# A change to a kernel

A Trainium2 kernel in raw Bass. Each change is traced through the code before it is run; then its result is given, and at the end why.

## The inputs

From the reference program:

~~~python
kernel_name = 'mk_adaln_d1_jaxref_r8_59bf88'
~~~

The reference program's inputs, by name, type and shape:

~~~text
L0_attn_x: float32 [8, 256, 256]
L0_attn_w_qkv: float32 [6144, 256]
L0_attn_w_out: float32 [256, 2048]
L0_ffn_gate_w: float32 [8, 256]
L0_ffn_w1: float32 [8, 512, 256]
L0_ffn_w2: float32 [8, 256, 512]
L0_ffn_w3: float32 [8, 512, 256]
L0_c: float32 [8, 256]
L0_wmod: float32 [256, 1536]
~~~

## The kernel

This version passes the check below. Parts that the changes do not touch are left out, as marked.

~~~python
from contextlib import ExitStack
import concourse.bass as bass
from concourse import mybir
F32 = mybir.dt.float32
F16 = mybir.dt.float16
I32 = mybir.dt.int32
ALU = mybir.AluOpType
ACT = mybir.ActivationFunctionType
AX = mybir.AxisListType
P = 128
B, S, D = 8, 256, 256
H, DH = 16, 128
E, F = 8, 512
T = B * S
NT = T // P
TT = S // P
KT = D // P
NMOD = 6
EPS = 1e-5
GATE_FLOOR = 0.25
W_UP = 64.0
V_UP = 16.0
P_UP = 256.0
O_UP = 16.0
PASSES = ((0, 0), (0, 1), (1, 0))
HQ = 4
NG = H // HQ
FT = F // P
FW = 2 * KT * F + FT * D
FPART = FW // NG
NB = 2 * T // P + E - 1
XR = E * T
G_UP = 16.0
FAR = 3.0e38
JITTER = 0.02
M16_AT, EXP_AT, ROUTE_OPS, TABLE_OPS = 13, 14, 26, 24
CHAIN = {"first": 0, "second": 7, "both": 12, "kept": 15, "weights": 17, "rows": 22}
LATE = ["gate", "add", "statistics", "moments", "normalise", "shift", "transpose", "logits",
        "first", "second", "both", "kept", "weights", "rows", "scatter 0", "scatter 1"]
PREP = ["normalise", "transpose", "modulate", "low half"]
TABLE = 24 + E * NT + 2 * NB * E
WCOLS = H * 3 * KT * DH
WALL = WCOLS + H * D
NCH = 16
CH = WALL // NCH
STAGES = 4
SOON = 3
# ... lines 48 to 52 left out
def build(nc, x, c, wmod, rope, wall, gate_w, fw, table, out, mscr, wscr, xrows, yrows):
    with ExitStack() as ctx:
        def sb(name, shape, dt=F32):
            return ctx.enter_context(nc.sbuf_tensor(name, shape, dt))
        def bank(name):
            return ctx.enter_context(nc.psum_tensor(name, [P, 512], F32))
        def sem(name):
            return ctx.enter_context(nc.semaphore(name))
# ... lines 61 to 70 left out
        xs = sb("xs", [P, NT, D])
        stage = sb("stage", [P, STAGES, CH])
# ... lines 73 to 79 left out
        g_abs = sb("g_abs", [B, 2 * D])
        m_row = sb("m_row", [B, 4, D])
        mB = sb("mB", [P, 4, D])
        held = sb("held", [P, 1])
        zeros = sb("zeros", [P, 512])
        stats = sb("stats", [P, NT, 6])
        mv = sb("mv", [P, NT, 2])
        rstd = sb("rstd", [P, NT])
        half_neg = sb("half_neg", [P, NT])
        z = sb("z", [P, TT, D])
        hmod = sb("hmod", [P, KT, S])
        h2 = sb("h2", [P, TT, D])
        h2T = sb("h2T", [P, KT, S])
        gw_sb = sb("gw_sb", [P, KT * E])
        ident = sb("ident", [P, P])
        qkc = sb("qkc", [P, 2, 512])
        rot = sb("rot", [P, 2, 512])
# ... lines 97 to 104 left out
        table_sb = sb("table_sb", [P, TABLE])
        tri16 = sb("tri16", [P, P], F16)
        ones16 = sb("ones16", [P, P], F16)
        lg = sb("lg", [P, 2, TT, E])
        hit = sb("hit", [P, TT, E])
        best = sb("best", [P, TT])
        top = sb("top", [P, 2, TT])
        sel = sb("sel", [P, 2, NT, E])
        absl = sb("absl", [P, 2, TT, E])
        diff = sb("diff", [P, 2, TT, E])
        keep = sb("keep", [P, 2, TT, E])
        ediff = sb("ediff", [P, 2, TT, E])
        psum_ = sb("psum_", [P, 2, TT])
        wts = sb("wts", [P, 2, NT])
        m16 = sb("m16", [P, TT, E], F16)
        base = sb("base", [P, E])
        row = sb("row", [P, TT, E])
        srow = sb("srow", [P, 2, TT, E])
        slot = sb("slot", [P, 2, NT])
        slot_i = sb("slot_i", [P, 2, TT], I32)
        cnt = sb("cnt", [P, E])
        over = sb("over", [P, E, NT])
        ends = sb("ends", [P, 2, E])
        shift = sb("shift", [P, E])
        moved = sb("moved", [P, 2 * NT, E])
        ypos = sb("ypos", [P, 2, NT])
        ypos_i = sb("ypos_i", [P, 2, NT], I32)
        bcmp = sb("bcmp", [P, NB, E])
        bexp = sb("bexp", [P, NB])
        brow = sb("brow", [P, NB])
        btab = sb("btab", [P, 2, NB], I32)
        xg = sb("xg", [P, 2, D])
        xT = sb("xT", [P, 2, 2, KT, P], F16)
        th = sb("th", [P, F])
        ua = sb("ua", [P, F])
        gg = sb("gg", [P, F])
        gT = sb("gT", [P, 2, FT, P], F16)
        y_sb = sb("y_sb", [P, 2, D])
        yg = stage[:, 0:2, :].rearrange("p a (j n) -> p (a j) n", n=D) \
            .rearrange("p (r j) n -> p r j n", j=2)
        gbB = stage[:, 2:4, :].rearrange("p a (j n) -> p (a j) n", n=D)
        t_first = table_sb[:, 0:TT * E].rearrange("p (t e) -> p t e", e=E)
        t_base = table_sb[:, 16:24]
        t_thr = table_sb[:, 24:24 + E * NT].rearrange("p (e k) -> p e k", k=NT)
        o = 24 + E * NT
        t_blk = table_sb[:, o:o + NB * E].rearrange("p (k e) -> p k e", e=E)
        t_exp = table_sb[:, o + NB * E:o + 2 * NB * E].rearrange("p (k e) -> p k e", e=E)
        b_qk, b_v, b_t, b_pt, b_s, b_pv, b_acc, b_ln = (
            bank(n) for n in ("b_qk", "b_v", "b_t", "b_pt", "b_s", "b_pv", "b_acc", "b_ln"))
        b_a = (b_qk, b_v)
        x_in, x_rest_in, small_in, w_in = sem("x_in"), sem("x_rest_in"), sem("small_in"), [sem(f"w_in{i}") for i in range(STAGES)]
# ... lines 156 to 175 left out
        scattered, bt, btab_done = sem("scattered"), sem("bt"), sem("btab_done")
        xg_in = [sem(f"xg_in{i}") for i in range(2)]
        y_st = [sem(f"y_st{i}") for i in range(2)]
        xt_mm, a_mm, gt_mm, b_mm, y_mm = (sem(n) for n in ("xt_mm", "a_mm", "gt_mm", "b_mm", "y_mm"))
        x_hi, tanhed, g_hi, y_out = (sem(n) for n in ("x_hi", "tanhed", "g_hi", "y_out"))
        x_lo, u_done, g_lo, gg_done = (sem(n) for n in ("x_lo", "u_done", "g_lo", "gg_done"))
        yg_in = [sem(f"yg_in{i}") for i in range(4)]
        gb_in, fin, fin_done, stored = sem("gb_in"), sem("fin"), sem("fin_done"), sem("stored")
        block = ctx.enter_context(nc.Block())
        def batch_steps(n, step, late, prep, first=None):
            for g in range(NG):
                for j in range(HQ):
                    if first:
                        first(g * HQ + j)
                    step(n * H + (g * HQ + j), j, n, g * HQ + j, g)
                    if late:
                        late(n - 1, LATE[g * HQ + j])
                    if prep and g * HQ + j < len(PREP):
                        prep(n + 1, PREP[g * HQ + j])
        def run_heads(step, late, prep, first, eng):
            for piece in PREP:
                prep(0, piece)
            for i in range(-HQ, 0):
                first(i)
                step(i, i % HQ, 0, i, 0)
            batch_steps(0, step, None, prep, first)
            with eng.Fori(1, B - 1) as n:
                batch_steps(n, step, late, prep)
            batch_steps(B - 1, step, late, None)
            for piece in ["project"] + LATE:
                late(B - 1, piece)
# ... lines 207 to 221 left out
        def wait(eng, s, value):
            if not (isinstance(value, int) and value <= 0):
                eng.wait_ge(s, value)
        def all_blocks(step, eng):
            for k in range(-2, 2):
                step(k, k % 2, (k - k % 2) // 2)
            with eng.Fori(1, (NB - 5) // 2) as r:
                for j in range(2):
                    step(r * 2 + j, j, r)
            for k in range((NB - 5) // 2 * 2, NB):
                step(k, k % 2, k // 2)
        def has(k, ahead):
            return not isinstance(k, int) or 0 <= k + ahead < NB
        @block.sync
        def _(sp):
            xt = x.rearrange("(t p) n -> p t n", p=P)
            sp.dma_start(xs[:, 0:TT, :], xt[:, 0:TT, :]).then_inc(x_in, 16)
            for k in range(STAGES):
                sp.dma_start(stage[:, k, :], wall[:, k * CH:(k + 1) * CH]).then_inc(w_in[k], 16)
            sp.dma_start(xs[:, TT:NT, :], xt[:, TT:NT, :]).then_inc(x_rest_in, 16)
            for k in range(STAGES, NCH):
                sp.wait_ge(w_lo, k + 1 - STAGES)
                sp.dma_start(stage[:, k % STAGES, :], wall[:, k * CH:(k + 1) * CH]) \
                    .then_inc(w_in[k % STAGES], 16)
                if k == NCH // 2:
                    sp.wait_ge(g_done, 3)
                    sp.dma_start(mscr, m_row[:, :, :].rearrange("b k n -> b (k n)")).then_inc(g_out, 16)
            sp.wait_ge(w_lo, NCH - STAGES + 1)
            sp.dma_start(stage[:, 0, 0:FPART], fw[0, :, 0:FPART]).then_inc(fw_in, 16)
            sp.wait_ge(g_out, 16)
            sp.dma_start(mB[:, :, :], mscr[0:1, :].partition_broadcast(P)).then_inc(m_in, 16)
            def part_out(b, g):
                sp.wait_ge(fw_lo, b * NG + (g + 1))
                dst = wscr[b, :, :, g * FPART:(g + 1) * FPART] if isinstance(b, int) else \
                    wscr[bass.ds(b, 1), :, :, g * FPART:(g + 1) * FPART].squeeze(0)
                sp.dma_start(dst, split16[:, :, :]).then_inc(fw_out, 16)
            def part_in(b, g):
                src = fw[b, :, g * FPART:(g + 1) * FPART] if isinstance(b, int) else \
                    fw[bass.ds(b, 1), :, g * FPART:(g + 1) * FPART].squeeze(0)
                sp.dma_start(stage[:, 0, 0:FPART], src).then_inc(fw_in, 16)
            def next_part(b, g):
                part_out(b, g)
                if isinstance(g, int) and g + 1 < NG:
                    part_in(b, g + 1)
                elif not isinstance(b, int):
                    part_in(b + 1, 0)
            next_part(0, 0)
            next_part(0, 1)
            with sp.Fori(1, B) as b:
                next_part(b - 1, 2)
                next_part(b - 1, 3)
                next_part(b, 0)
                next_part(b, 1)
                sp.wait_ge(h2_done, b * 2)
                sp.dma_start(mB[:, :, :], mscr[bass.ds(b, 1), :].partition_broadcast(P)).then_inc(m_in, 16)
            next_part(B - 1, 2)
            next_part(B - 1, 3)
            sp.wait_ge(fw_out, 16 * B * NG)
            sp.wait_ge(v_mm, B * H)
            sp.wait_ge(qk_mm, B * H)
            for e in range(E):
                if e * 2 * FW + 2 * FW > cuts[2]:
                    sp.wait_ge(o_mm, B)
                sp.dma_start(arena[:, e * 2 * FW:(e + 1) * 2 * FW],
                             wscr[e].rearrange("p a n -> p (a n)")).then_inc(w_ffn, 16)
                sp.wait_ge(w_ffn, 16 * (e + 1))
            sp.dma_start(gbB, mscr[:, D:2 * D].unsqueeze(0).partition_broadcast(P)).then_inc(gb_in, 16)
            for b in range(B):
                sp.wait_ge(fin_done, (b + 1) * TT)
                sp.dma_start(out[b].rearrange("(t p) n -> p t n", p=P), xs[:, b * TT:(b + 1) * TT, :]) \
                    .then_inc(stored, 16)
            sp.wait_ge(stored, 16 * B)
        @block.gpsimd
        def _(pool):
            pool.memset(ident[:, :], 0.0).then_inc(consts, 1)
            pool.memset(tri16[:, :], 1.0).then_inc(consts, 1)
            pool.memset(half_neg[:, :], -0.5).then_inc(consts, 1)
            pool.memset(zeros[:, :], 0.0).then_inc(consts, 1)
            pool.memset(ones16[:, :], 1.0).then_inc(consts, 1)
            pool.wait_ge(consts, 5)
            pool.affine_select(out=ident[:, :], in_=ident[:, :], compare_op=ALU.not_equal, fill=1.0,
                               base=0, pattern=[[-1, P]], channel_multiplier=1).then_inc(consts, 1)
            pool.affine_select(out=tri16[:, :], in_=tri16[:, :], compare_op=ALU.is_gt, fill=0.0,
                               base=0, pattern=[[1, P]], channel_multiplier=-1).then_inc(consts, 1)
            pool.wait_ge(ln_mv, TT + 1)
            pool.tensor_tensor(rstd[:, 0:TT], mv[:, 0:TT, 1], half_neg[:, 0:TT], ALU.pow).then_inc(ln_rstd, 1)
            pool.wait_ge(rope_in, 16)
            def first(i):
                if i == 0:
                    pool.wait_ge(ln_mv, NT + 2)
                    pool.tensor_tensor(rstd[:, TT:NT], mv[:, TT:NT, 1], half_neg[:, TT:NT], ALU.pow) \
                        .then_inc(ln_rstd, 1)
                if i // 4 == 1:
                    q, n = i % 4, XR // P * D // 4
                    xflat = xrows.rearrange("(p r) n -> p (r n)", p=P)
                    pool.dma_start(xflat[:, q * n:(q + 1) * n].rearrange("p (r n) -> p r n", n=512),
                                   zeros[:, :].unsqueeze(1).to_broadcast([P, n // 512, 512])) \
                        .then_inc(scattered, 16)
            def prep(b, piece):
                if piece == "low half":
                    pool.wait_ge(ln_mod, b * KT + KT)
                    pool.tensor_tensor(hT[:, 1, bass.ds(b, 1), :, :].squeeze(1), hmod[:, :, :],
                                       hT[:, 0, bass.ds(b, 1), :, :].squeeze(1), ALU.subtract) \
                        .then_inc(ln_lo, 1)
# ... lines 326 to 340 left out
            def late(b, piece):
                if piece == "moments":
                    pool.wait_ge(l2_mv, (b + 1) * (TT + 1))
                    pool.tensor_tensor(rstd[:, 0:TT], mv[:, 0:TT, 1], half_neg[:, 0:TT], ALU.pow) \
                        .then_inc(l2_rstd, 1)
                if piece == "normalise":
                    pool.wait_ge(scattered, (b + 1) * 64)
                    pool.wait_ge(l2_z, (b + 1) * TT)
                    pool.wait_ge(m_in, (b + 1) * 16)
                    pool.tensor_tensor(h2[:, :, :], z[:, :, :], mB[:, 2:3, :].to_broadcast([P, TT, D]),
                                       ALU.mult).then_inc(h2_done, 1)
                if piece == "shift":
                    pool.wait_ge(h2_done, b * 2 + 1)
                    pool.tensor_tensor(h2[:, :, :], h2[:, :, :], mB[:, 3:4, :].to_broadcast([P, TT, D]),
                                       ALU.add).then_inc(h2_done, 1)
                if piece == "scatter 0":
                    pool.wait_ge(rt, (b + 1) * ROUTE_OPS)
                    pool.tensor_tensor(held[:, :], half_neg[:, 0:1], half_neg[:, 1:2], ALU.mult)
                if piece in ("scatter 0", "scatter 1"):
                    q = int(piece[-1])
                    for t in range(TT):
                        pool.indirect_dma_start(
                            xrows, bass.IndirectOffsetOnAxis(ap=slot_i[:, q, t:t + 1], axis=0),
                            h2[:, t, :], None).then_inc(scattered, 16)
            run_heads(step, late, prep, first, pool)
            def put(k, j, r):
                if has(k, 0):
                    pool.wait_ge(y_out, k + 1)
                    pool.dma_start(yrows[bass.ds(k * P, P), :], y_sb[:, j, :]).then_inc(y_st[j], 16)
            all_blocks(put, pool)
            for j in range(2):
                pool.wait_ge(y_st[j], 16 * ((NB + 1 - j) // 2))
            pool.wait_ge(bt, TABLE_OPS)
            def gather(t, k):
                for q in range(2):
                    pool.indirect_dma_start(
                        yg[:, k, q, :], None, yrows,
                        bass.IndirectOffsetOnAxis(ap=ypos_i[:, q, t:t + 1], axis=0)) \
                        .then_inc(yg_in[k], 16)
            for k in range(4):
                gather(k, k)
            for t in range(4, NT):
                pool.wait_ge(fin_done, t - 3)
                gather(t, t % 4)
        @block.scalar
        def _(act):
            act.dma_start(c_sb[:, :], c).then_inc(c_in, 16)
            act.dma_start(wmod_sb, wmod).then_inc(wmod_in, 16)
            act.dma_start(rope_sb[:, :, :], rope).then_inc(rope_in, 16)
            act.dma_start(gw_sb[:, :], gate_w).then_inc(small_in, 16)
            act.dma_start(table_sb[:, :], table).then_inc(small_in, 16)
            act.wait_ge(c_in, 16)
            act.activation(c_tanh[:, :], c_sb[:, :], ACT.Tanh, scale=0.5).then_inc(c_t, 1)
            def first(i):
                for n in chunks_before(i):
                    act.wait_ge(w_in[n % STAGES], n // STAGES * 16 + 16)
                    act.activation(weights_chunk(0, n), stage[:, n % STAGES, :], ACT.Copy, scale=W_UP) \
                        .then_inc(w_hi, 1)
            def prep(b, piece):
                if piece == "transpose":
                    act.wait_ge(mod_done, 2)
                    act.wait_ge(ln_t, b + 1)
                    for kt in range(KT):
                        act.activation(hT[:, 0, bass.ds(b, 1), kt, :].squeeze(1), b_ln[:, kt * S:(kt + 1) * S],
                                       ACT.Identity, bias=modT[:, kt, bass.ds(b, 1)],
                                       scale=modT[:, KT + kt, bass.ds(b, 1)]).then_inc(ln_hi, 1)
# ... lines 407 to 444 left out
            def late(b, piece):
# ... lines 446 to 449 left out
                if piece == "kept":
                    act.wait_ge(rt, b * ROUTE_OPS + EXP_AT)
                    act.activation(ediff[:, :, :, :], diff[:, :, :, :], ACT.Exp).then_inc(rt_exp, 1)
            run_heads(step, late, prep, first, act)
            act.wait_ge(btab_done, 1)
            act.wait_ge(scattered, (B + 1) * 64)
            def get(k, slot):
                start = act.value_load(btab[0:1, 1, bass.ds(k, 1)], min_val=0, max_val=XR - P)
                act.dma_start(xg[:, slot, :], xrows[bass.ds(start, P), :]).then_inc(xg_in[slot], 16)
            get(0, 0)
            get(1, 1)
            def ffn(k, j, r):
                if has(k, 2):
                    act.wait_ge(xt_mm, k + 3)
                    wait(act, b_mm, k + 1)
                    act.activation(xT[:, j, 0, :, :], b_t[:, 0:D].rearrange("p (k s) -> p k s", k=KT),
                                   ACT.Copy).then_inc(x_hi, 1)
                if has(k, 4):
                    get(k + 4, j)
                if has(k, 0):
                    act.wait_ge(gt_mm, k + 1)
                    wait(act, y_mm, k)
                    act.activation(gT[:, 0, :, :], b_pt[:, :].rearrange("p (k s) -> p k s", k=FT), ACT.Copy,
                                   scale=G_UP / (2 * W_UP * W_UP)).then_inc(g_hi, 1)
# ... lines 474 to 478 left out
                if has(k, 0):
                    act.wait_ge(y_mm, k + 1)
                    wait(act, y_st[j], r * 16)
                    act.activation(y_sb[:, j, :], b_pv[:, 0:D], ACT.Copy).then_inc(y_out, 1)
            all_blocks(ffn, act)
        @block.vector
        def _(dve):
            def low_half(out, full, scale, hi):
                return dve.scalar_tensor_tensor(out=out, in0=full, scalar=scale, in1=hi,
                                                op0=ALU.mult, op1=ALU.subtract)
# ... lines 489 to 533 left out
            def first(i):
# ... lines 535 to 538 left out
                if i == -2:
# ... lines 540 to 549 left out
                    dve.scalar_tensor_tensor(out=m_row[:, 0:2, :], in0=g_sign[:, :].rearrange("b (k n) -> b k n", k=2),
                                             scalar=-unit, in1=g_abs[:, :].rearrange("b (k n) -> b k n", k=2),
                                             op0=ALU.add, op1=ALU.mult).then_inc(g_done, 1)
                    dve.tensor_scalar(m_row[:, 2, :], b_pv[0:B, 0:D], 1.0, None, ALU.add).then_inc(g_done, 1)
                    dve.tensor_copy(m_row[:, 3, :], b_pv[0:B, D:2 * D]).then_inc(g_done, 1)
                if i == -1:
                    dve.wait_ge(small_in, 32)
                    dve.tensor_copy(base[:, :], t_base)
                    dve.wait_ge(x_rest_in, 16)
                    statistics(TT, NT)
# ... lines 560 to 599 left out
            def late(b, piece):
                tiles = bass.ds(b * TT, TT)
                done = [CHAIN.get(piece, 0)]
                def link(ins):
                    done[0] += 1
                    ins.then_inc(rt, 1)
                    dve.wait_ge(rt, b * ROUTE_OPS + done[0])
# ... lines 607 to 631 left out
                                          ALU.subtract, ALU.mult).then_inc(l2_z, 1)
                if piece == "first":
                    dve.wait_ge(logit_mm, b + 1)
                    link(dve.tensor_copy(lg[:, 0, :, :], b_ln[:, 0:TT * E].rearrange("p (t e) -> p t e", e=E)))
                if piece in ("first", "second"):
                    q = ("first", "second").index(piece)
                    link(dve.tensor_reduce(top[:, q, :], lg[:, q, :, :], AX.X, ALU.max))
                    link(dve.tensor_tensor(hit[:, :, :], lg[:, q, :, :],
                                           top[:, q, :].unsqueeze(2).to_broadcast([P, TT, E]), ALU.is_equal))
                    link(dve.tensor_tensor(hit[:, :, :], hit[:, :, :], t_first, ALU.mult))
                    link(dve.tensor_reduce(best[:, :], hit[:, :, :], AX.X, ALU.max))
                    link(dve.tensor_tensor(sel[:, q, tiles, :], hit[:, :, :],
                                           best[:, :].unsqueeze(2).to_broadcast([P, TT, E]), ALU.is_equal))
                if piece == "first":
                    link(dve.scalar_tensor_tensor(out=lg[:, 1, :, :], in0=sel[:, 0, tiles, :], scalar=-FAR,
                                                  in1=lg[:, 0, :, :], op0=ALU.mult, op1=ALU.add))
                topb = top[:, :, :].unsqueeze(3).to_broadcast([P, 2, TT, E])
                if piece == "both":
                    link(dve.tensor_tensor(m16[:, :, :], sel[:, 0, tiles, :], sel[:, 1, tiles, :], ALU.add))
                    assert done[0] == M16_AT
                    link(dve.tensor_tensor(diff[:, :, :, :], lg[:, :, :, :], topb, ALU.subtract))
                    assert done[0] == EXP_AT
# ... lines 654 to 668 left out
                    link(dve.tensor_tensor(base[:, :], base[:, :], ranks[:, TT, :], ALU.add))
                if piece == "rows":
                    for q in range(2):
                        link(dve.tensor_tensor(srow[:, q, :, :], sel[:, q, tiles, :], row[:, :, :], ALU.mult))
                    link(dve.tensor_reduce(slot[:, :, tiles], srow[:, :, :, :], AX.X, ALU.add))
                    link(dve.tensor_scalar(slot_i[:, :, :], slot[:, :, tiles], 1.0, None, ALU.mult))
                    assert done[0] == ROUTE_OPS
            run_heads(step, late, prep, first, dve)
            steps = [0]
            def link(ins):
                steps[0] += 1
                ins.then_inc(bt, 1)
                dve.wait_ge(bt, steps[0])
            def over_blocks(v):
                return v.unsqueeze(1).to_broadcast([P, NB, E])
            link(dve.tensor_tensor(cnt[:, :], base[:, :], t_base, ALU.subtract))
            link(dve.tensor_tensor(over[:, :, :], cnt[:, :].unsqueeze(2).to_broadcast([P, E, NT]), t_thr,
                                   ALU.is_gt))
            link(dve.tensor_reduce(cnt[:, :], over[:, :, :], AX.X, ALU.add))
# ... lines 688 to 702 left out
            link(dve.tensor_reduce(brow[:, :], bcmp[:, :, :], AX.X, ALU.add))
            link(dve.scalar_tensor_tensor(out=brow[:, :], in0=t_blk[:, :, 0], scalar=float(P), in1=brow[:, :],
                                          op0=ALU.mult, op1=ALU.subtract))
            link(dve.tensor_scalar(btab[:, 1, :], brow[:, :], float(XR - P), None, ALU.min))
            dve.tensor_copy(btab[:, 0, :], bexp[:, :]).then_inc(btab_done, 1)
            link(dve.tensor_tensor(moved[:, :, :], sel[:, :, :, :].rearrange("p a t e -> p (a t) e"),
                                   shift[:, :].unsqueeze(1).to_broadcast([P, 2 * NT, E]), ALU.mult))
            link(dve.tensor_reduce(ypos[:, :, :].rearrange("p a t -> p (a t)"), moved[:, :, :], AX.X, ALU.add))
            link(dve.tensor_tensor(ypos[:, :, :], ypos[:, :, :], slot[:, :, :], ALU.add))
            link(dve.tensor_copy(ypos_i[:, :, :], ypos[:, :, :]))
            assert steps[0] == TABLE_OPS
            def ffn(k, j, r):
                if has(k, 2):
                    dve.wait_ge(x_hi, k + 3)
                    low_half(xT[:, j, 1, :, :], b_t[:, 0:D].rearrange("p (k s) -> p k s", k=KT), 1.0,
                             xT[:, j, 0, :, :]).then_inc(x_lo, 1)
                if has(k, 0):
                    dve.wait_ge(g_hi, k + 1)
                    low_half(gT[:, 1, :, :], b_pt[:, :].rearrange("p (k s) -> p k s", k=FT),
                             G_UP / (2 * W_UP * W_UP), gT[:, 0, :, :]).then_inc(g_lo, 1)
                if has(k, 1):
# ... lines 724 to 729 left out
                    dve.wait_ge(b_mm, k + 2)
                    dve.tensor_tensor(gg[:, :], ua[:, :], b_s[:, :], ALU.mult).then_inc(gg_done, 1)
            all_blocks(ffn, dve)
            dve.wait_ge(gb_in, 16)
            with dve.Fori(0, NT // 4) as r:
                for k in range(4):
                    t = r * 4 + k
                    tile = bass.ds(t, 1)
                    dve.wait_ge(yg_in[k], r * 32 + 32)
                    dve.tensor_scalar(yg[:, k, 0, :], yg[:, k, 0, :], wts[:, 0, tile], None, ALU.mult) \
                        .then_inc(fin, 1)
                    dve.wait_ge(fin, r * 12 + (3 * k + 1))
                    dve.scalar_tensor_tensor(out=yg[:, k, 0, :], in0=yg[:, k, 1, :], scalar=wts[:, 1, tile],
                                             in1=yg[:, k, 0, :], op0=ALU.mult, op1=ALU.add).then_inc(fin, 1)
                    dve.wait_ge(fin, r * 12 + (3 * k + 2))
                    dve.tensor_tensor(yg[:, k, 0, :], yg[:, k, 0, :],
                                      gbB[:, bass.ds(r * 2 + k // 2, 1), :].squeeze(1), ALU.mult).then_inc(fin, 1)
                    dve.wait_ge(fin, r * 12 + (3 * k + 3))
                    dve.tensor_tensor(xs[:, tile, :].squeeze(1), xs[:, tile, :].squeeze(1), yg[:, k, 0, :],
                                      ALU.add).then_inc(fin_done, 1)
        @block.tensor
        def _(pe):
            pe.wait_ge(c_s, 2)
# ... lines 753 to 759 left out
            def first(i):
# ... lines 761 to 766 left out
                                              stop=(kt == KT - 1))
                    m.then_inc(g_mm, 1)
                if i == 0:
                    pe.wait_ge(small_in, 32)
                if i <= HQ:
                    heads = -(-(i + HQ + 1) * 3 * KT * DH // CH)
                    pe.wait_ge(w_lo, heads if i < 1 else WCOLS // CH + 1 if i < HQ else NCH)
            def prep(b, piece):
                if piece == "transpose":
                    pe.wait_ge(ln_z, b * TT + TT)
                    for kt in range(KT):
                        for t in range(TT):
                            m = pe.transpose(b_ln[:, kt * S + t * P:kt * S + (t + 1) * P],
                                             hmod[:, t, kt * P:(kt + 1) * P], ident[:, :])
                    m.then_inc(ln_t, 1)
# ... lines 782 to 922 left out
def kernel(**inputs):
# ... lines 924 to 946 left out
    w2 = a["L0_ffn_w2"].reshape(E, D, FT, P).transpose(0, 3, 2, 1).reshape(E, P, FT * D)
    fw = np.concatenate([w1, w3, w2], axis=2)
    e, blk = np.arange(E), np.arange(NB)
    table = np.concatenate([np.tile(E - e, TT), e * T, np.tile(P * np.arange(NT), E),
                            np.repeat(blk, E), np.tile(e, NB)]).astype(np.float32)
    table = np.tile(table, (P, 1))
    assert table.shape == (P, TABLE)
    data = {"in_x": x, "in_c": c, "in_wmod": wmod, "in_rope": rope, "in_wall": wall,
            "in_gate_w": gate_w, "in_fw": fw, "in_table": table}
    data = {k: np.ascontiguousarray(t) for k, t in data.items()}
    nc = bacc.Bacc("TRN2", target_bir_lowering=False, num_devices=1)
    aps = [nc.dram_tensor(k, t.shape, F32, kind="ExternalInput").ap() for k, t in data.items()]
    out = nc.dram_tensor("out_x", (B, S, D), F32, kind="ExternalOutput").ap()
    scratch = [nc.dram_tensor(k, shape, dt, kind="Internal").ap() for k, shape, dt in (
        ("mod_rows", (B, 4 * D), F32), ("ffn_halves", (E, P, 2, FW), F16),
        ("expert_rows", (XR, D), F32), ("result_rows", (NB * P, D), F32))]
    build(nc, *aps, out, *scratch)
    r = run(nc, [data], core_ids=[0])
    return r.results[0]["out_x"]
~~~

## The check

Each version is built for the chip and then run in the instruction-level simulator with its race detector on. The run must end, and the outputs must be finite and agree with the reference within bounds. A version can fail by a data race, a semaphore race, a deadlock, NaN or inf, wrong values, a read of memory that it has not written, or a refusal by the build. The simulator fills memory that was never written with NaN and refuses most reads of bytes that still belong to an earlier tile. The race detector takes semaphore waits and drains, with what follows from them, as order. Queue order serves between TensorE's matmuls and transposes, except in the row-tile case below; on another engine it does not order a compute instruction's write after an earlier compute instruction's read, whatever the distance. It also counts as data races, when nothing orders them, two engines on one PSUM bank and 32-partition quadrant, reads included; two matmuls from different row tiles of one tiling mode into one bank and quadrant; and two Pool instructions in which different Q7 cores both read or both write the same 16 partitions, the cores being counted from each operand's start partition. A wait on an engine's compute instruction covers its earlier compute instructions. Most reads of SBUF or PSUM bytes last written under another tensor's name are refused, padding included.

## Change 1, to the kernel above

~~~diff
--- before.py
+++ after.py
@@ -29,16 +29,17 @@
 FW = 2 * KT * F + FT * D
 FPART = FW // NG
 NB = 2 * T // P + E - 1
-XR = E * T
+XS = T + P
+XW = D + 2
 G_UP = 16.0
 FAR = 3.0e38
 JITTER = 0.02
-M16_AT, EXP_AT, ROUTE_OPS, TABLE_OPS = 13, 14, 26, 24
+M16_AT, EXP_AT, ROUTE_OPS, TABLE_OPS = 13, 14, 26, 21
 CHAIN = {"first": 0, "second": 7, "both": 12, "kept": 15, "weights": 17, "rows": 22}
 LATE = ["gate", "add", "statistics", "moments", "normalise", "shift", "transpose", "logits",
         "first", "second", "both", "kept", "weights", "rows", "scatter 0", "scatter 1"]
 PREP = ["normalise", "transpose", "modulate", "low half"]
-TABLE = 24 + E * NT + 2 * NB * E
+TABLE = 24 + E * NT + 2 * NB * E + NT
 WCOLS = H * 3 * KT * DH
 WALL = WCOLS + H * D
 NCH = 16
@@ -80,15 +81,15 @@
         g_abs = sb("g_abs", [B, 2 * D])
         m_row = sb("m_row", [B, 4, D])
         mB = sb("mB", [P, 4, D])
-        held = sb("held", [P, 1])
-        zeros = sb("zeros", [P, 512])
+        held = sb("held", [P, 2])
+        zeros = sb("zeros", [P, XW])
         stats = sb("stats", [P, NT, 6])
         mv = sb("mv", [P, NT, 2])
         rstd = sb("rstd", [P, NT])
         half_neg = sb("half_neg", [P, NT])
         z = sb("z", [P, TT, D])
         hmod = sb("hmod", [P, KT, S])
-        h2 = sb("h2", [P, TT, D])
+        h2 = sb("h2", [P, TT, XW])
         h2T = sb("h2T", [P, KT, S])
         gw_sb = sb("gw_sb", [P, KT * E])
         ident = sb("ident", [P, P])
@@ -107,9 +108,9 @@
         ones16 = sb("ones16", [P, P], F16)
         lg = sb("lg", [P, 2, TT, E])
         hit = sb("hit", [P, TT, E])
-        best = sb("best", [P, TT])
+        second = sb("second", [P, TT])
         top = sb("top", [P, 2, TT])
-        sel = sb("sel", [P, 2, NT, E])
+        sel = sb("sel", [P, 2, TT, E])
         absl = sb("absl", [P, 2, TT, E])
         diff = sb("diff", [P, 2, TT, E])
         keep = sb("keep", [P, 2, TT, E])
@@ -120,28 +121,30 @@
         base = sb("base", [P, E])
         row = sb("row", [P, TT, E])
         srow = sb("srow", [P, 2, TT, E])
-        slot = sb("slot", [P, 2, NT])
+        slot = sb("slot", [P, 2, TT])
         slot_i = sb("slot_i", [P, 2, TT], I32)
         cnt = sb("cnt", [P, E])
         over = sb("over", [P, E, NT])
         ends = sb("ends", [P, 2, E])
         shift = sb("shift", [P, E])
-        moved = sb("moved", [P, 2 * NT, E])
-        ypos = sb("ypos", [P, 2, NT])
-        ypos_i = sb("ypos_i", [P, 2, NT], I32)
+        free_i = sb("free_i", [P, E], I32)
         bcmp = sb("bcmp", [P, NB, E])
         bexp = sb("bexp", [P, NB])
         brow = sb("brow", [P, NB])
+        bfirst = sb("bfirst", [P, NB])
+        code = sb("code", [P, NB])
+        code_i = sb("code_i", [P, 2], I32)
         btab = sb("btab", [P, 2, NB], I32)
-        xg = sb("xg", [P, 2, D])
+        xg = sb("xg", [P, 2, XW])
         xT = sb("xT", [P, 2, 2, KT, P], F16)
         th = sb("th", [P, F])
         ua = sb("ua", [P, F])
         gg = sb("gg", [P, F])
         gT = sb("gT", [P, 2, FT, P], F16)
         y_sb = sb("y_sb", [P, 2, D])
-        yg = stage[:, 0:2, :].rearrange("p a (j n) -> p (a j) n", n=D) \
-            .rearrange("p (r j) n -> p r j n", j=2)
+        yg = [t.rearrange("p (q t n) -> p q t n", q=2, t=TT) for t in (
+            stage[:, 0, :], stage[:, 1, :], qkc[:, :, :].rearrange("p a n -> p (a n)"),
+            rot[:, :, :].rearrange("p a n -> p (a n)"))]
         gbB = stage[:, 2:4, :].rearrange("p a (j n) -> p (a j) n", n=D)
         t_first = table_sb[:, 0:TT * E].rearrange("p (t e) -> p t e", e=E)
         t_base = table_sb[:, 16:24]
@@ -149,6 +152,7 @@
         o = 24 + E * NT
         t_blk = table_sb[:, o:o + NB * E].rearrange("p (k e) -> p k e", e=E)
         t_exp = table_sb[:, o + NB * E:o + 2 * NB * E].rearrange("p (k e) -> p k e", e=E)
+        t_token = table_sb[:, o + 2 * NB * E:TABLE]
         b_qk, b_v, b_t, b_pt, b_s, b_pv, b_acc, b_ln = (
             bank(n) for n in ("b_qk", "b_v", "b_t", "b_pt", "b_s", "b_pv", "b_acc", "b_ln"))
         b_a = (b_qk, b_v)
@@ -179,8 +183,12 @@
         xt_mm, a_mm, gt_mm, b_mm, y_mm = (sem(n) for n in ("xt_mm", "a_mm", "gt_mm", "b_mm", "y_mm"))
         x_hi, tanhed, g_hi, y_out = (sem(n) for n in ("x_hi", "tanhed", "g_hi", "y_out"))
         x_lo, u_done, g_lo, gg_done = (sem(n) for n in ("x_lo", "u_done", "g_lo", "gg_done"))
+        tails, tails_zero, coding, coded, code_out, held_done = (
+            sem(n) for n in ("tails", "tails_zero", "coding", "coded", "code_out", "held_done"))
         yg_in = [sem(f"yg_in{i}") for i in range(4)]
-        gb_in, fin, fin_done, stored = sem("gb_in"), sem("fin"), sem("fin_done"), sem("stored")
+        gb_in, stored = sem("gb_in"), sem("stored")
+        fin_first, fin_both, fin_gated, fin_done = (
+            sem(n) for n in ("fin_first", "fin_both", "fin_gated", "fin_done"))
         block = ctx.enter_context(nc.Block())
         def batch_steps(n, step, late, prep, first=None):
             for g in range(NG):
@@ -286,10 +294,21 @@
                              wscr[e].rearrange("p a n -> p (a n)")).then_inc(w_ffn, 16)
                 sp.wait_ge(w_ffn, 16 * (e + 1))
             sp.dma_start(gbB, mscr[:, D:2 * D].unsqueeze(0).partition_broadcast(P)).then_inc(gb_in, 16)
+            for j in range(2):
+                sp.wait_ge(y_st[j], 16 * ((NB + 1 - j) // 2))
+            results = yrows.rearrange("(q r) n -> r q n", q=2)
+            def fetch(b):
+                for t in range(TT):
+                    row = 1 + b * S + t * P
+                    sp.dma_start(yg[b % 4][:, :, t, :], results[row:row + P]).then_inc(yg_in[b % 4], 16)
+            for b in range(4):
+                fetch(b)
             for b in range(B):
-                sp.wait_ge(fin_done, (b + 1) * TT)
+                sp.wait_ge(fin_done, b + 1)
                 sp.dma_start(out[b].rearrange("(t p) n -> p t n", p=P), xs[:, b * TT:(b + 1) * TT, :]) \
                     .then_inc(stored, 16)
+                if b + 4 < B:
+                    fetch(b + 4)
             sp.wait_ge(stored, 16 * B)
         @block.gpsimd
         def _(pool):
@@ -298,6 +317,7 @@
             pool.memset(half_neg[:, :], -0.5).then_inc(consts, 1)
             pool.memset(zeros[:, :], 0.0).then_inc(consts, 1)
             pool.memset(ones16[:, :], 1.0).then_inc(consts, 1)
+            pool.dma_start(table_sb[:, :], table).then_inc(scattered, 16)
             pool.wait_ge(consts, 5)
             pool.affine_select(out=ident[:, :], in_=ident[:, :], compare_op=ALU.not_equal, fill=1.0,
                                base=0, pattern=[[-1, P]], channel_multiplier=1).then_inc(consts, 1)
@@ -311,12 +331,6 @@
                     pool.wait_ge(ln_mv, NT + 2)
                     pool.tensor_tensor(rstd[:, TT:NT], mv[:, TT:NT, 1], half_neg[:, TT:NT], ALU.pow) \
                         .then_inc(ln_rstd, 1)
-                if i // 4 == 1:
-                    q, n = i % 4, XR // P * D // 4
-                    xflat = xrows.rearrange("(p r) n -> p (r n)", p=P)
-                    pool.dma_start(xflat[:, q * n:(q + 1) * n].rearrange("p (r n) -> p r n", n=512),
-                                   zeros[:, :].unsqueeze(1).to_broadcast([P, n // 512, 512])) \
-                        .then_inc(scattered, 16)
             def prep(b, piece):
                 if piece == "low half":
                     pool.wait_ge(ln_mod, b * KT + KT)
@@ -344,18 +358,18 @@
                     pool.tensor_tensor(rstd[:, 0:TT], mv[:, 0:TT, 1], half_neg[:, 0:TT], ALU.pow) \
                         .then_inc(l2_rstd, 1)
                 if piece == "normalise":
-                    pool.wait_ge(scattered, (b + 1) * 64)
+                    pool.wait_ge(scattered, b * 64 + 16)
                     pool.wait_ge(l2_z, (b + 1) * TT)
                     pool.wait_ge(m_in, (b + 1) * 16)
-                    pool.tensor_tensor(h2[:, :, :], z[:, :, :], mB[:, 2:3, :].to_broadcast([P, TT, D]),
+                    pool.tensor_tensor(h2[:, :, 0:D], z[:, :, :], mB[:, 2:3, :].to_broadcast([P, TT, D]),
                                        ALU.mult).then_inc(h2_done, 1)
                 if piece == "shift":
                     pool.wait_ge(h2_done, b * 2 + 1)
-                    pool.tensor_tensor(h2[:, :, :], h2[:, :, :], mB[:, 3:4, :].to_broadcast([P, TT, D]),
+                    pool.tensor_tensor(h2[:, :, 0:D], h2[:, :, 0:D], mB[:, 3:4, :].to_broadcast([P, TT, D]),
                                        ALU.add).then_inc(h2_done, 1)
                 if piece == "scatter 0":
                     pool.wait_ge(rt, (b + 1) * ROUTE_OPS)
-                    pool.tensor_tensor(held[:, :], half_neg[:, 0:1], half_neg[:, 1:2], ALU.mult)
+                    pool.tensor_tensor(held[:, 0:1], half_neg[:, 0:1], half_neg[:, 1:2], ALU.mult)
                 if piece in ("scatter 0", "scatter 1"):
                     q = int(piece[-1])
                     for t in range(TT):
@@ -365,30 +379,27 @@
             run_heads(step, late, prep, first, pool)
             def put(k, j, r):
                 if has(k, 0):
+                    wait(pool, held_done, k)
                     pool.wait_ge(y_out, k + 1)
-                    pool.dma_start(yrows[bass.ds(k * P, P), :], y_sb[:, j, :]).then_inc(y_st[j], 16)
+                    pool.wait_ge(code_out, k + 1)
+                    pool.tensor_tensor(held[:, 1:2], half_neg[:, 0:1], half_neg[:, 1:2], ALU.mult) \
+                        .then_inc(held_done, 1)
+                    pool.indirect_dma_start(
+                        yrows, bass.IndirectOffsetOnAxis(ap=code_i[:, j:j + 1], axis=0),
+                        y_sb[:, j, :], None).then_inc(y_st[j], 16)
             all_blocks(put, pool)
-            for j in range(2):
-                pool.wait_ge(y_st[j], 16 * ((NB + 1 - j) // 2))
-            pool.wait_ge(bt, TABLE_OPS)
-            def gather(t, k):
-                for q in range(2):
-                    pool.indirect_dma_start(
-                        yg[:, k, q, :], None, yrows,
-                        bass.IndirectOffsetOnAxis(ap=ypos_i[:, q, t:t + 1], axis=0)) \
-                        .then_inc(yg_in[k], 16)
-            for k in range(4):
-                gather(k, k)
-            for t in range(4, NT):
-                pool.wait_ge(fin_done, t - 3)
-                gather(t, t % 4)
+            for b in range(B):
+                y = yg[b % 4][:, 1, :, :]
+                pool.wait_ge(gb_in, 16)
+                pool.wait_ge(fin_both, (b + 1) * TT)
+                pool.tensor_tensor(y, y, gbB[:, b:b + 1, :].to_broadcast([P, TT, D]), ALU.mult) \
+                    .then_inc(fin_gated, 1)
         @block.scalar
         def _(act):
             act.dma_start(c_sb[:, :], c).then_inc(c_in, 16)
             act.dma_start(wmod_sb, wmod).then_inc(wmod_in, 16)
             act.dma_start(rope_sb[:, :, :], rope).then_inc(rope_in, 16)
             act.dma_start(gw_sb[:, :], gate_w).then_inc(small_in, 16)
-            act.dma_start(table_sb[:, :], table).then_inc(small_in, 16)
             act.wait_ge(c_in, 16)
             act.activation(c_tanh[:, :], c_sb[:, :], ACT.Tanh, scale=0.5).then_inc(c_t, 1)
             def first(i):
@@ -451,10 +462,15 @@
                     act.wait_ge(rt, b * ROUTE_OPS + EXP_AT)
                     act.activation(ediff[:, :, :, :], diff[:, :, :, :], ACT.Exp).then_inc(rt_exp, 1)
             run_heads(step, late, prep, first, act)
+            act.wait_ge(tails, 1)
+            for e in range(E):
+                row = act.value_load(free_i[0:1, e:e + 1], min_val=e * XS, max_val=e * XS + T)
+                act.dma_start(xrows[bass.ds(row, P), :], zeros[:, :]).then_inc(tails_zero, 16)
             act.wait_ge(btab_done, 1)
-            act.wait_ge(scattered, (B + 1) * 64)
+            act.wait_ge(scattered, B * 64 + 16)
+            act.wait_ge(tails_zero, 16 * E)
             def get(k, slot):
-                start = act.value_load(btab[0:1, 1, bass.ds(k, 1)], min_val=0, max_val=XR - P)
+                start = act.value_load(btab[0:1, 1, bass.ds(k, 1)], min_val=0, max_val=E * XS - P)
                 act.dma_start(xg[:, slot, :], xrows[bass.ds(start, P), :]).then_inc(xg_in[slot], 16)
             get(0, 0)
             get(1, 1)
@@ -465,6 +481,7 @@
                     act.activation(xT[:, j, 0, :, :], b_t[:, 0:D].rearrange("p (k s) -> p k s", k=KT),
                                    ACT.Copy).then_inc(x_hi, 1)
                 if has(k, 4):
+                    act.wait_ge(coded, k + 3)
                     get(k + 4, j)
                 if has(k, 0):
                     act.wait_ge(gt_mm, k + 1)
@@ -481,6 +498,10 @@
                     wait(act, y_st[j], r * 16)
                     act.activation(y_sb[:, j, :], b_pv[:, 0:D], ACT.Copy).then_inc(y_out, 1)
             all_blocks(ffn, act)
+            for t in range(NT):
+                b, y = t // TT, yg[t // TT % 4][:, 0, t % TT, :]
+                act.wait_ge(yg_in[b % 4], (b // 4 + 1) * TT * 16)
+                act.activation(y, y, ACT.Copy, scale=wts[:, 0, t:t + 1]).then_inc(fin_first, 1)
         @block.vector
         def _(dve):
             def low_half(out, full, scale, hi):
@@ -553,7 +574,7 @@
                     dve.tensor_scalar(m_row[:, 2, :], b_pv[0:B, 0:D], 1.0, None, ALU.add).then_inc(g_done, 1)
                     dve.tensor_copy(m_row[:, 3, :], b_pv[0:B, D:2 * D]).then_inc(g_done, 1)
                 if i == -1:
-                    dve.wait_ge(small_in, 32)
+                    dve.wait_ge(scattered, 16)
                     dve.tensor_copy(base[:, :], t_base)
                     dve.wait_ge(x_rest_in, 16)
                     statistics(TT, NT)
@@ -632,22 +653,24 @@
                                           ALU.subtract, ALU.mult).then_inc(l2_z, 1)
                 if piece == "first":
                     dve.wait_ge(logit_mm, b + 1)
+                    dve.tensor_scalar(h2[:, :, D], t_token[:, tiles], 1.0, None, ALU.mult)
                     link(dve.tensor_copy(lg[:, 0, :, :], b_ln[:, 0:TT * E].rearrange("p (t e) -> p t e", e=E)))
                 if piece in ("first", "second"):
                     q = ("first", "second").index(piece)
+                    best = (h2[:, :, D + 1], second[:, :])[q]
                     link(dve.tensor_reduce(top[:, q, :], lg[:, q, :, :], AX.X, ALU.max))
                     link(dve.tensor_tensor(hit[:, :, :], lg[:, q, :, :],
                                            top[:, q, :].unsqueeze(2).to_broadcast([P, TT, E]), ALU.is_equal))
                     link(dve.tensor_tensor(hit[:, :, :], hit[:, :, :], t_first, ALU.mult))
-                    link(dve.tensor_reduce(best[:, :], hit[:, :, :], AX.X, ALU.max))
-                    link(dve.tensor_tensor(sel[:, q, tiles, :], hit[:, :, :],
-                                           best[:, :].unsqueeze(2).to_broadcast([P, TT, E]), ALU.is_equal))
+                    link(dve.tensor_reduce(best, hit[:, :, :], AX.X, ALU.max))
+                    link(dve.tensor_tensor(sel[:, q, :, :], hit[:, :, :],
+                                           best.unsqueeze(2).to_broadcast([P, TT, E]), ALU.is_equal))
                 if piece == "first":
-                    link(dve.scalar_tensor_tensor(out=lg[:, 1, :, :], in0=sel[:, 0, tiles, :], scalar=-FAR,
+                    link(dve.scalar_tensor_tensor(out=lg[:, 1, :, :], in0=sel[:, 0, :, :], scalar=-FAR,
                                                   in1=lg[:, 0, :, :], op0=ALU.mult, op1=ALU.add))
                 topb = top[:, :, :].unsqueeze(3).to_broadcast([P, 2, TT, E])
                 if piece == "both":
-                    link(dve.tensor_tensor(m16[:, :, :], sel[:, 0, tiles, :], sel[:, 1, tiles, :], ALU.add))
+                    link(dve.tensor_tensor(m16[:, :, :], sel[:, 0, :, :], sel[:, 1, :, :], ALU.add))
                     assert done[0] == M16_AT
                     link(dve.tensor_tensor(diff[:, :, :, :], lg[:, :, :, :], topb, ALU.subtract))
                     assert done[0] == EXP_AT
@@ -669,9 +692,9 @@
                     link(dve.tensor_tensor(base[:, :], base[:, :], ranks[:, TT, :], ALU.add))
                 if piece == "rows":
                     for q in range(2):
-                        link(dve.tensor_tensor(srow[:, q, :, :], sel[:, q, tiles, :], row[:, :, :], ALU.mult))
-                    link(dve.tensor_reduce(slot[:, :, tiles], srow[:, :, :, :], AX.X, ALU.add))
-                    link(dve.tensor_scalar(slot_i[:, :, :], slot[:, :, tiles], 1.0, None, ALU.mult))
+                        link(dve.tensor_tensor(srow[:, q, :, :], sel[:, q, :, :], row[:, :, :], ALU.mult))
+                    link(dve.tensor_reduce(slot[:, :, :], srow[:, :, :, :], AX.X, ALU.add))
+                    link(dve.tensor_scalar(slot_i[:, :, :], slot[:, :, :], 1.0, None, ALU.mult))
                     assert done[0] == ROUTE_OPS
             run_heads(step, late, prep, first, dve)
             steps = [0]
@@ -681,6 +704,7 @@
                 dve.wait_ge(bt, steps[0])
             def over_blocks(v):
                 return v.unsqueeze(1).to_broadcast([P, NB, E])
+            dve.tensor_copy(free_i[:, :], base[:, :]).then_inc(tails, 1)
             link(dve.tensor_tensor(cnt[:, :], base[:, :], t_base, ALU.subtract))
             link(dve.tensor_tensor(over[:, :, :], cnt[:, :].unsqueeze(2).to_broadcast([P, E, NT]), t_thr,
                                    ALU.is_gt))
@@ -703,20 +727,26 @@
             link(dve.tensor_reduce(brow[:, :], bcmp[:, :, :], AX.X, ALU.add))
             link(dve.scalar_tensor_tensor(out=brow[:, :], in0=t_blk[:, :, 0], scalar=float(P), in1=brow[:, :],
                                           op0=ALU.mult, op1=ALU.subtract))
-            link(dve.tensor_scalar(btab[:, 1, :], brow[:, :], float(XR - P), None, ALU.min))
+            link(dve.tensor_scalar(btab[:, 1, :], brow[:, :], base[:, E - 1:E], None, ALU.min))
+            link(dve.tensor_scalar(bfirst[:, :], bexp[:, :], -1.0, float(E), ALU.mult, ALU.add))
             dve.tensor_copy(btab[:, 0, :], bexp[:, :]).then_inc(btab_done, 1)
-            link(dve.tensor_tensor(moved[:, :, :], sel[:, :, :, :].rearrange("p a t e -> p (a t) e"),
-                                   shift[:, :].unsqueeze(1).to_broadcast([P, 2 * NT, E]), ALU.mult))
-            link(dve.tensor_reduce(ypos[:, :, :].rearrange("p a t -> p (a t)"), moved[:, :, :], AX.X, ALU.add))
-            link(dve.tensor_tensor(ypos[:, :, :], ypos[:, :, :], slot[:, :, :], ALU.add))
-            link(dve.tensor_copy(ypos_i[:, :, :], ypos[:, :, :]))
             assert steps[0] == TABLE_OPS
             def ffn(k, j, r):
                 if has(k, 2):
+                    col = bass.ds(k + 2, 1)
+                    dve.wait_ge(xg_in[j], r * 16 + 32)
+                    dve.tensor_scalar(code[:, col], xg[:, j, D + 1:D + 2], bfirst[:, col], T + 1.0,
+                                      ALU.not_equal, ALU.mult).then_inc(coding, 1)
+                    dve.wait_ge(coding, k + 3)
+                    dve.tensor_tensor(code[:, col], code[:, col], xg[:, j, D:D + 1], ALU.add).then_inc(coded, 1)
                     dve.wait_ge(x_hi, k + 3)
                     low_half(xT[:, j, 1, :, :], b_t[:, 0:D].rearrange("p (k s) -> p k s", k=KT), 1.0,
                              xT[:, j, 0, :, :]).then_inc(x_lo, 1)
                 if has(k, 0):
+                    dve.wait_ge(coded, k + 1)
+                    wait(dve, y_st[j], r * 16)
+                    dve.tensor_scalar(code_i[:, j:j + 1], code[:, bass.ds(k, 1)], 1.0, None, ALU.mult) \
+                        .then_inc(code_out, 1)
                     dve.wait_ge(g_hi, k + 1)
                     low_half(gT[:, 1, :, :], b_pt[:, :].rearrange("p (k s) -> p k s", k=FT),
                              G_UP / (2 * W_UP * W_UP), gT[:, 0, :, :]).then_inc(g_lo, 1)
@@ -730,23 +760,20 @@
                     dve.wait_ge(b_mm, k + 2)
                     dve.tensor_tensor(gg[:, :], ua[:, :], b_s[:, :], ALU.mult).then_inc(gg_done, 1)
             all_blocks(ffn, dve)
-            dve.wait_ge(gb_in, 16)
-            with dve.Fori(0, NT // 4) as r:
-                for k in range(4):
-                    t = r * 4 + k
-                    tile = bass.ds(t, 1)
-                    dve.wait_ge(yg_in[k], r * 32 + 32)
-                    dve.tensor_scalar(yg[:, k, 0, :], yg[:, k, 0, :], wts[:, 0, tile], None, ALU.mult) \
-                        .then_inc(fin, 1)
-                    dve.wait_ge(fin, r * 12 + (3 * k + 1))
-                    dve.scalar_tensor_tensor(out=yg[:, k, 0, :], in0=yg[:, k, 1, :], scalar=wts[:, 1, tile],
-                                             in1=yg[:, k, 0, :], op0=ALU.mult, op1=ALU.add).then_inc(fin, 1)
-                    dve.wait_ge(fin, r * 12 + (3 * k + 2))
-                    dve.tensor_tensor(yg[:, k, 0, :], yg[:, k, 0, :],
-                                      gbB[:, bass.ds(r * 2 + k // 2, 1), :].squeeze(1), ALU.mult).then_inc(fin, 1)
-                    dve.wait_ge(fin, r * 12 + (3 * k + 3))
-                    dve.tensor_tensor(xs[:, tile, :].squeeze(1), xs[:, tile, :].squeeze(1), yg[:, k, 0, :],
-                                      ALU.add).then_inc(fin_done, 1)
+            def add_result(b):
+                rows = xs[:, b * TT:(b + 1) * TT, :]
+                dve.wait_ge(fin_gated, b + 1)
+                dve.tensor_tensor(rows, rows, yg[b % 4][:, 1, :, :], ALU.add).then_inc(fin_done, 1)
+            for b in range(B):
+                for t in range(TT):
+                    y = yg[b % 4][:, :, t, :]
+                    tile = b * TT + t
+                    dve.wait_ge(fin_first, tile + 1)
+                    dve.scalar_tensor_tensor(out=y[:, 1, :], in0=y[:, 1, :], scalar=wts[:, 1, tile:tile + 1],
+                                             in1=y[:, 0, :], op0=ALU.mult, op1=ALU.add).then_inc(fin_both, 1)
+                if b > 0:
+                    add_result(b - 1)
+            add_result(B - 1)
         @block.tensor
         def _(pe):
             pe.wait_ge(c_s, 2)
@@ -767,7 +794,7 @@
                                               stop=(kt == KT - 1))
                     m.then_inc(g_mm, 1)
                 if i == 0:
-                    pe.wait_ge(small_in, 32)
+                    pe.wait_ge(small_in, 16)
                 if i <= HQ:
                     heads = -(-(i + HQ + 1) * 3 * KT * DH // CH)
                     pe.wait_ge(w_lo, heads if i < 1 else WCOLS // CH + 1 if i < HQ else NCH)
@@ -947,9 +974,10 @@
     w2 = a["L0_ffn_w2"].reshape(E, D, FT, P).transpose(0, 3, 2, 1).reshape(E, P, FT * D)
     fw = np.concatenate([w1, w3, w2], axis=2)
     e, blk = np.arange(E), np.arange(NB)
-    table = np.concatenate([np.tile(E - e, TT), e * T, np.tile(P * np.arange(NT), E),
+    table = np.concatenate([np.tile(E - e, TT), e * XS, np.tile(P * np.arange(NT), E),
                             np.repeat(blk, E), np.tile(e, NB)]).astype(np.float32)
-    table = np.tile(table, (P, 1))
+    token = np.arange(T, dtype=np.float32).reshape(NT, P).T + 1
+    table = np.concatenate([np.tile(table, (P, 1)), token], axis=1)
     assert table.shape == (P, TABLE)
     data = {"in_x": x, "in_c": c, "in_wmod": wmod, "in_rope": rope, "in_wall": wall,
             "in_gate_w": gate_w, "in_fw": fw, "in_table": table}
@@ -959,7 +987,7 @@
     out = nc.dram_tensor("out_x", (B, S, D), F32, kind="ExternalOutput").ap()
     scratch = [nc.dram_tensor(k, shape, dt, kind="Internal").ap() for k, shape, dt in (
         ("mod_rows", (B, 4 * D), F32), ("ffn_halves", (E, P, 2, FW), F16),
-        ("expert_rows", (XR, D), F32), ("result_rows", (NB * P, D), F32))]
+        ("expert_rows", (E * XS, XW), F32), ("result_rows", (2 * (T + 1), D), F32))]
     build(nc, *aps, out, *scratch)
     r = run(nc, [data], core_ids=[0])
     return r.results[0]["out_x"]
~~~

### Trace

1. The diff in order.
   - Constants: XS = 2176, XW = 258, TABLE_OPS 24→21, TABLE grows by NT = 16.
   - Buffers: `held` [P,2], `zeros` [P,258], `h2` and `xg` 258 wide, `sel` and `slot` per batch. `free_i`, `bfirst`, `code` and `code_i` are new, and `ypos` and `moved` go. `yg` is four 1024-float views of stage 0, stage 1, `qkc` and `rot`.
   - Semaphores: tails, tails_zero, coding, coded, code_out, held_done, fin_first, fin_both, fin_gated.
   - SP fetches results. Pool loads the table, stops zeroing `xrows`, scatters results and gates. ACT zeroes eight tails and scales. DVE writes token and first-expert columns, computes codes and adds. PE waits for small_in 16.
   - Host: table base e*XS plus tokens. Scratch is (17408, 258) and (4098, 256).

2. Table and counts. The table now raises `scattered` by 16. DVE's first(-1) waits for `scattered` 16 before reading `t_base`. The first scatter needs rt, which DVE raises later, so no scatter can meet that wait. Normalise waits for b*64+16: 16 at b=0, 80 at b=1, 464 at b=7. ACT waits for 528 = 8*64+16. small_in has one producer, and PE wants 16. TABLE_OPS loses four links and gains `bfirst`: 24-4+1 = 21. Counts agree.

3. Are columns D and D+1 of `h2` free when DVE writes them? DVE is past logit_mm b+1. The logits depend on h2_done, and Pool's normalise first waited for every scatter of batch b-1. The unlinked token write precedes linked DVE instructions, and the scatter waits for rt (b+1)*26, which covers it. PE uses 0:D only. The transpose's own waits are in left-out lines. `sel` and `slot` reuse has waits on rt after each earlier reader. That place holds.

4. Are unwritten `xrows` rows read? Expert e fills from e*2176 up to base[e], and ACT zeroes 128 rows from base[e]. The largest is 7*2176+2048 = 17280, plus 128 = 17408, the tensor's end. A used block starts below base[e], so it ends below base[e]+128. Surplus blocks are clipped to base[7] and read only zeros. The formula for `shift` and `brow` is partly left out. ACT waits for tails_zero 128 and all scatters before get(0,0). `zeros` was set by Pool long before, through the chain to DVE's tails. Tail zeroing may run beside the last scatters, but its rows start at base[e], above every slot: disjoint by actual address.

5. Code values. Column D+1 is E minus the first expert and `bfirst` is E minus the block's expert. Equal gives 0 + token+1, in 1..2048. Unequal gives 2049 + token+1, in 2050..4097. A padding row holds zeros and `bfirst` is at least 1, so its code is 2049 + 0 = 2049. The fetch reads `results[row:row+P]` from 1 to 2048 in each half, so rows 0 and 2049 are never read. Each real row is written once. Values are right if the puts land.

6. Semaphores of the FFN pipeline. k=-2, j=0, r=-1: xg_in[0] 16, coding 1, coded 1. k=0: xg_in[0] 32, coded 3. k=20, r=10: xg_in[0] 192, coded 23. k=36, r=18: xg_in[0] 320, the twenty even blocks. ACT's get(k+4) waits for coded k+3, so DVE has read `xg` slot j before the overwrite; xt_mm k+3 covers PE. `code_i[:, j]` is rewritten after y_st[j] r*16, which is put k-2 complete. ACT's new coded wait needs only DVE's first work of the same trip, whose data came by get two trips before. No cycle appears in the printed lines; parts of ffn are left out.

7. Are two puts in flight able to write the same DRAM bytes? Put k waits for held_done k, y_out k+1 and code_out k+1. The last two depend on y_st[j] at r*16, the same-parity put k-2. Put k-1 signals the other y_st, and no printed line before put k waits for it. held_done is raised by a Pool tensor_tensor issued before the DMA, so it says nothing of that DMA's completion. So put k-1 and put k may overlap in time.

8. Do their rows meet? NB = 39. There are 4096 assignments; used blocks are the sum of ceil(count/128) over eight experts, usually about 36. Blocks 37 and 38 are then wholly surplus, all 128 codes being 2049, with the other parity's `y_sb` as source. Both write bytes 2049*1024 onward of `yrows`. The Trainium skill's DMA page says two DMAs through one queue are unordered and that only the completion semaphore orders them. It also asks for unique indices within one scatter; there one writer lands. Between puts 37 and 38 the pair is write against write with no wait. The old puts wrote separate 128-row ranges.

9. Could it escape? The values do not matter, since row 2049 is never fetched. The detector's treatment of data-dependent rows is not printed. The old code let four scatters into `xrows` overlap with distinct rows, so it does not show that equal rows are accepted. By the stated rule, unordered writes to the same DRAM count.

10. Final stage. SP waits for y_st 320 and 304, all 39 puts. Those follow y_out, code_out and the heads, so `qkc` and `rot` are idle; stage 0 was released by fw_lo. yg_in[b%4] is 32 then 64. ACT scales q=0, DVE combines, Pool gates after fin_both (b+1)*2, and DVE adds after fin_gated b+1. fetch(4) follows fin_done 1, after every reader of yg[0]. DVE's q=1 read is ordered through fin_first, behind ACT's yg_in wait. For b=7: fin_first 16, fin_both 16, fin_gated 8, fin_done 8. `gbB` sits in stage 2 and 3, clear of `yg`. ACT Copy with a [P,1] scale is an operand form the engine takes.

11. Weighing. Arithmetic, counts, coverage of memory and the final pipeline hold. The remaining fault is the shared padding row 2049, written by neighbouring result scatters with different completion semaphores and no wait between them. It arises whenever adjacent blocks both hold padding, near certain at the tail. The forecast is a data race on `yrows`, with doubt over whether the detector resolves indirect rows on one queue.

Verdict before the run: it fails with a data race (chance of passing: 47 in 100).

### Result

The version failed with a data race.

~~~text
RaceCondition: Single-core race (core 0)
WRITE(result_rows) without proper synchronization with prior op WRITE(result_rows) that updates y_st0 to 304, but this WRITE only waited on y_st0 >= 288. Both are SDMA packets (numbered per (queue, engine) ring, over the whole run, in the order their producers registered them): prior is packets on SWDGE queue 0 (qPoolDynamic) engines 7,8,9,10,11,12,13,14,15 (#69 on engine 0); current is packets on SWDGE queue 0 (qPoolDynamic) engines 0,1,2,3,4,5,6,7,8,9,10,11,12,13,14,15 (#70 on engine 0): the two DMAs spray these bytes over their engines differently (or the simulator does not know which engin [cut]
Prior Instruction I-801 :  PL DMACopy out=[dt.float32@result_rows_set:[[256, 4098], [1, 256]]] in=[dt.float32@y_sb_set:[[512, 128], [1, 256]], dt.int32@code_i_set:[[2, 128], [1, 1]], R[Pool_last_index_799]] queue=qPoolDynamic mode=Copy oob_is_err=True cce_op=AluOpType.bypass single_packet=False ant_dge_precooked=False  update:S[y_st0]+=16
Current Instruction I-808 :  PL DMACopy out=[dt.float32@result_rows_set:[[256, 4098], [1, 256]]] in=[dt.float32@y_sb_set+256:[[512, 128], [1, 256]], dt.int32@code_i_set+1:[[2, 128], [1, 1]], R[Pool_last_index_806]] queue=qPoolDynamic mode=Copy oob_is_err=True cce_op=AluOpType.bypass single_packet=False ant_dge_precooked=False  update:S[y_st1]+=16
~~~

## Trying a fix

Steps 7 and 8 found this fault. In the message, cut at its end, I-801 is put 36, which raises y_st0 to 304, and I-808 is put 37 on y_st1, knowing only y_st0 >= 288 through put 36's own inputs. Each put needs its predecessor's full count.

~~~diff
--- before.py
+++ after.py
@@ -383,4 +383,5 @@
                     pool.wait_ge(y_out, k + 1)
                     pool.wait_ge(code_out, k + 1)
+                    wait(pool, y_st[1 - j], (r + j) * 16)
                     pool.tensor_tensor(held[:, 1:2], half_neg[:, 0:1], half_neg[:, 1:2], ALU.mult) \
                         .then_inc(held_done, 1)
~~~

Put 37 now waits for y_st0 at 304 and put 38 for y_st1 at 304, so each scatter into row 2049 follows the previous one's completion. Put 0 waits for nothing, and put k needs only put k-1, already issued, so no cycle arises. The earlier same-parity waits keep their counts. The main risk is a fault in the final stage, which the failed run may not have reached; its printed counts and buffer reuse agree. Chance of passing: 83 in 100.

The patched version passed the check.

The run confirms that waiting for the previous put's full count closes the reported race, and that the final stage passes; the patched version was not run on a chip. "Put 0 waits for nothing" is false: the added wait and the one on `held_done` are skipped, but `y_out` and `code_out` still hold it. The patch adds more order than needed: puts whose rows differ no longer overlap. Row 2049 still repeats within one scatter, against the unique-index rule.

## Why change 1 failed

The deciding rule is that a write after an earlier write is ordered neither within one ring nor across engines; a wait for the earlier DMA's full completion count orders them, and put 37 had none. Before the change, `yrows[bass.ds(k * P, P), :]` gave every put its own 128 rows, so overlapping puts never met. On a chip the failing version's output should be unharmed (not run): `fetch` reads rows 1..2048 and 2050..4097, and row 2049 has no reader.

The trace in hindsight. The forecast was right. Steps 7 and 8 decided it and hold. In step 8's example, with 36 used blocks numbered 0..35, block 36 is surplus too. The reported pair is puts 36 and 37, one pair earlier than the step's example. The result settles step 9's doubt: the detector does report equal indirect rows on one queue, at least where the two scatters spray them over different engines. Step 8's "usually about 36" was an estimate, and step 5's "`bfirst` is at least 1" and step 4's block starts rested partly on left-out lines.

To carry over. When a change sends padding rows of an indirect scatter to one dummy row, check whether two such scatters can be in flight together. An unread row still counts as a written location for the race detector, and a semaphore on a compute instruction issued before a DMA does not cover that DMA.
